# Reordering of the edge-preparation stage: run flags and targets, key and flag stores, record load, and a hold on the dense stream

A Trainium2 kernel in raw Bass, reviewed for correctness before it was run.

## The reference

~~~python
import numpy as np
import jax
import jax.numpy as jnp
def _softmax(x, axis=-1):
    return jax.nn.softmax(x, axis=axis)
def _gelu(x):
    return jax.nn.gelu(x, approximate=True)
def _silu(x):
    return jax.nn.silu(x)
def _sigmoid(x):
    return jax.nn.sigmoid(x)
def _layernorm(x, axis=-1, eps=1e-05):
    m = jnp.mean(x, axis=axis, keepdims=True)
    v = jnp.var(x, axis=axis, keepdims=True)
    return (x - m) / jnp.sqrt(v + eps)
def _scatter_add(tgt, idx, src, axis=0):
    return tgt.at[idx].add(src)
def _segment_sum(src, seg, n):
    return jax.ops.segment_sum(src, seg, n)
kernel_name = 'mk_gnn_preln_d4_gnn_r64_33214a'
def setup_inputs(seed: int=0):
    np.random.seed(seed)
    _w = jnp.asarray
    def _rec_inputs():
        import jax
        import jax.numpy as jnp
        _gk = jax.random.key(seed)
        x = -0.0003713 + 1 * jax.random.normal(jax.random.fold_in(_gk, 1), (100000, 128), jnp.float32)
        src = jax.random.randint(jax.random.fold_in(_gk, 2), (25000,), 0, 100000, jnp.int32)
        dst = jnp.minimum((100000 * jax.random.uniform(jax.random.fold_in(_gk, 3), (25000,)) ** 2.0).astype(jnp.int32), 99999)
        _o = jnp.argsort(dst, stable=True)
        src = src[_o]
        dst = dst[_o]
        edge_attr_4 = -0.00166765 + 0.999426 * jax.random.normal(jax.random.fold_in(_gk, 12), (25000, 4), jnp.float32)
        edge_attr_8 = -0.00016606 + 0.999594 * jax.random.normal(jax.random.fold_in(_gk, 13), (25000, 8), jnp.float32)
        edge_type_8 = jax.random.randint(jax.random.fold_in(_gk, 15), (25000,), 0, 8, jnp.int32)
        edge_weight = jax.random.uniform(jax.random.fold_in(_gk, 16), (25000,), jnp.float32, 0.0, 1)
        node_vec1 = 0.00192408 + 1.00201 * jax.random.normal(jax.random.fold_in(_gk, 17), (100000, 1), jnp.float32)
        node_vec1_n2 = 0.00192408 + 1.00201 * jax.random.normal(jax.random.fold_in(_gk, 18), (100000, 1), jnp.float32)
        return (x, src, dst, edge_attr_4, edge_attr_8, edge_type_8, edge_weight, node_vec1, node_vec1_n2)
    x, src, dst, edge_attr_4, edge_attr_8, edge_type_8, edge_weight, node_vec1, node_vec1_n2 = _rec_inputs()
    def _L0_gnn_setup():
        import jax, jax.numpy as jnp
        import numpy as np
        N_NODES = 100000
        N_EDGES = 50000
        D_IN = 128
        D_OUT = 128
        key = jax.random.key(seed)
        k1, k2, k3, k4, k5, k6 = jax.random.split(key, 6)
        inputs = jax.random.normal(k1, (N_NODES, D_IN), dtype=jnp.float32)
        edge_row = jax.random.randint(k2, (N_EDGES,), 0, N_NODES, dtype=jnp.int32)
        edge_col = jax.random.randint(k3, (N_EDGES,), 0, N_NODES, dtype=jnp.int32)
        edge_weight = jax.random.uniform(k4, (N_EDGES,), dtype=jnp.float32)
        limit = float(np.sqrt(6.0 / (D_IN + D_OUT)))
        weight = jax.random.uniform(k5, (D_IN, D_OUT), minval=-limit, maxval=limit, dtype=jnp.float32)
        bias = jnp.zeros((D_OUT,), dtype=jnp.float32)
        return {'inputs': inputs, 'edge_row': edge_row, 'edge_col': edge_col, 'edge_weight': edge_weight, 'weight': weight, 'bias': bias}
    _L0_gnn_all = _L0_gnn_setup()
    _L0_gnn_in = {k: v for k, v in _L0_gnn_all.items() if k in ('weight', 'bias')}
    del _L0_gnn_all
    def _L1_gnn_setup():
        import jax, jax.numpy as jnp
        import numpy as np
        N = 100000
        E = 25000
        D = 128
        H = 4
        C = D // H
        def leaky(x, slope):
            return jnp.where(x >= 0, x, slope * x)
        key = jax.random.key(seed)
        ks = jax.random.split(key, 12)
        s = 1.0 / np.sqrt(D)
        return {'x': jax.random.normal(ks[0], (N, D), jnp.float32), 'edge_index': jax.random.randint(ks[1], (2, E), 0, N, jnp.int32), 'edge_type': jax.random.randint(ks[2], (E,), 0, 8, jnp.int32), 'W1': jax.random.normal(ks[3], (D, D), jnp.float32) * s, 'b1': jnp.zeros((D,), jnp.float32), 'Wg': jax.random.normal(ks[4], (D, D), jnp.float32) * s, 'att_src': jax.random.normal(ks[5], (1, H, C), jnp.float32) * s, 'att_dst': jax.random.normal(ks[6], (1, H, C), jnp.float32) * s, 'bias_g': jnp.zeros((D,), jnp.float32), 'W2': jax.random.normal(ks[7], (D, D), jnp.float32) * s, 'b2': jnp.zeros((D,), jnp.float32)}
    _L1_gnn_all = _L1_gnn_setup()
    _L1_gnn_in = {k: v for k, v in _L1_gnn_all.items() if k in ('W1', 'b1', 'Wg', 'att_src', 'att_dst', 'bias_g', 'W2', 'b2')}
    del _L1_gnn_all
    def _L2_gnn_setup():
        import jax, jax.numpy as jnp
        import numpy as np
        from jax.ops import segment_sum
        N = 100000
        M = 20000
        E = 25000
        D_IN = 128
        D_OUT = 128
        key = jax.random.key(seed)
        k1, k2, k3, k4, k5, k6 = jax.random.split(key, 6)
        x = jax.random.normal(k1, (N, D_IN), dtype=jnp.float32)
        node_idx = jax.random.randint(k2, (E,), 0, N)
        he_idx = jax.random.randint(k3, (E,), 0, M)
        hyperedge_index = jnp.stack([node_idx, he_idx], axis=0)
        hyperedge_weight = jax.random.uniform(k4, (M,), dtype=jnp.float32)
        W = jax.random.normal(k5, (D_OUT, D_IN), dtype=jnp.float32) / np.sqrt(D_IN)
        b = jax.random.normal(k6, (D_OUT,), dtype=jnp.float32) * 0.01
        return {'x': x, 'hyperedge_index': hyperedge_index, 'hyperedge_weight': hyperedge_weight, 'W': W, 'b': b}
    _L2_gnn_all = _L2_gnn_setup()
    _L2_gnn_in = {k: v for k, v in _L2_gnn_all.items() if k in ('hyperedge_weight', 'W', 'b')}
    del _L2_gnn_all
    def _L3_gnn_setup():
        import jax, jax.numpy as jnp
        import numpy as np
        N = 25000
        E = 6250
        MUL = 32
        NSC = 8
        HID = 64
        WNUM = 4 * MUL
        NUM_NEIGH = 16.0
        INV_SQRT3 = 1.0 / np.sqrt(3.0)
        key = jax.random.key(seed)
        ks = jax.random.split(key, 13)
        return {'node_input': jax.random.normal(ks[0], (N, 4 * MUL), jnp.float32), 'node_attr_input': jax.random.normal(ks[1], (N, 1), jnp.float32), 'node_attr_output': jax.random.normal(ks[2], (N, 1), jnp.float32), 'edge_src': jax.random.randint(ks[3], (E,), 0, N), 'edge_dst': jax.random.randint(ks[4], (E,), 0, N), 'edge_attr': jax.random.normal(ks[5], (E, 4), jnp.float32), 'edge_scalar_attr': jax.random.normal(ks[6], (E, NSC), jnp.float32), 'w1_s': jax.random.normal(ks[7], (MUL, MUL), jnp.float32), 'w1_v': jax.random.normal(ks[8], (MUL, MUL), jnp.float32), 'Wfc1': jax.random.normal(ks[9], (NSC, HID), jnp.float32), 'Wfc2': jax.random.normal(ks[10], (HID, WNUM), jnp.float32), 'w2_s': jax.random.normal(ks[11], (2, MUL, MUL), jnp.float32), 'w2_v': jax.random.normal(ks[12], (2, MUL, MUL), jnp.float32)}
    _L3_gnn_all = _L3_gnn_setup()
    _L3_gnn_in = {k: v for k, v in _L3_gnn_all.items() if k in ('w1_s', 'w1_v', 'Wfc1', 'Wfc2', 'w2_s', 'w2_v')}
    del _L3_gnn_all
    return {'x': x, 'src': src, 'dst': dst, 'edge_attr_4': edge_attr_4, 'edge_attr_8': edge_attr_8, 'edge_type_8': edge_type_8, 'edge_weight': edge_weight, 'node_vec1': node_vec1, 'node_vec1_n2': node_vec1_n2, 'L0_gnn_weight': _L0_gnn_in['weight'], 'L0_gnn_bias': _L0_gnn_in['bias'], 'L1_gnn_W1': _L1_gnn_in['W1'], 'L1_gnn_b1': _L1_gnn_in['b1'], 'L1_gnn_Wg': _L1_gnn_in['Wg'], 'L1_gnn_att_src': _L1_gnn_in['att_src'], 'L1_gnn_att_dst': _L1_gnn_in['att_dst'], 'L1_gnn_bias_g': _L1_gnn_in['bias_g'], 'L1_gnn_W2': _L1_gnn_in['W2'], 'L1_gnn_b2': _L1_gnn_in['b2'], 'L2_gnn_hyperedge_weight': _L2_gnn_in['hyperedge_weight'], 'L2_gnn_W': _L2_gnn_in['W'], 'L2_gnn_b': _L2_gnn_in['b'], 'L3_gnn_w1_s': _L3_gnn_in['w1_s'], 'L3_gnn_w1_v': _L3_gnn_in['w1_v'], 'L3_gnn_Wfc1': _L3_gnn_in['Wfc1'], 'L3_gnn_Wfc2': _L3_gnn_in['Wfc2'], 'L3_gnn_w2_s': _L3_gnn_in['w2_s'], 'L3_gnn_w2_v': _L3_gnn_in['w2_v']}
def reference(x, src, dst, edge_attr_4, edge_attr_8, edge_type_8, edge_weight, node_vec1, node_vec1_n2, L0_gnn_weight, L0_gnn_bias, L1_gnn_W1, L1_gnn_b1, L1_gnn_Wg, L1_gnn_att_src, L1_gnn_att_dst, L1_gnn_bias_g, L1_gnn_W2, L1_gnn_b2, L2_gnn_hyperedge_weight, L2_gnn_W, L2_gnn_b, L3_gnn_w1_s, L3_gnn_w1_v, L3_gnn_Wfc1, L3_gnn_Wfc2, L3_gnn_w2_s, L3_gnn_w2_v):
    import jax
    import jax.numpy as jnp
    def _L0_gnn_ref(inputs, edge_row, edge_col, edge_weight, weight, bias):
        import jax, jax.numpy as jnp
        import numpy as np
        N_NODES = 100000
        N_EDGES = 50000
        D_IN = 128
        D_OUT = 128
        support = inputs @ weight
        messages = edge_weight[:, None] * support[edge_col]
        out = jax.ops.segment_sum(messages, edge_row, num_segments=N_NODES)
        return out + bias
    def _L1_gnn_ref(x, edge_index, edge_type, W1, b1, Wg, att_src, att_dst, bias_g, W2, b2):
        import jax, jax.numpy as jnp
        import numpy as np
        N = 100000
        E = 25000
        D = 128
        H = 4
        C = D // H
        def leaky(x, slope):
            return jnp.where(x >= 0, x, slope * x)
        x = leaky(x, 0.01) @ W1.T + b1
        h = (x @ Wg.T).reshape(N, H, C)
        a_src = jnp.sum(h * att_src, axis=-1)
        a_dst = jnp.sum(h * att_dst, axis=-1)
        src, dst = (edge_index[0], edge_index[1])
        alpha = leaky(a_src[src] + a_dst[dst], 0.2)
        amax = jax.ops.segment_max(alpha, dst, num_segments=N)
        amax = jnp.where(jnp.isfinite(amax), amax, 0.0)
        ex = jnp.exp(alpha - amax[dst])
        denom = jax.ops.segment_sum(ex, dst, num_segments=N)
        coeff = ex / (denom[dst] + 1e-16)
        msg = h[src] * coeff[:, :, None]
        out = jax.ops.segment_sum(msg, dst, num_segments=N)
        out = out.reshape(N, H * C) + bias_g
        out = leaky(out, 0.01) @ W2.T + b2
        return out
    def _L2_gnn_ref(x, hyperedge_index, hyperedge_weight, W, b):
        import jax, jax.numpy as jnp
        import numpy as np
        from jax.ops import segment_sum
        N = 100000
        M = 20000
        E = 25000
        D_IN = 128
        D_OUT = 128
        node_idx = hyperedge_index[0]
        he_idx = hyperedge_index[1]
        num_nodes = x.shape[0]
        num_he = hyperedge_weight.shape[0]
        d_e = segment_sum(jnp.ones_like(he_idx, dtype=x.dtype), he_idx, num_segments=num_he)
        d_e = jnp.clip(d_e, 1.0, None)
        d_v = segment_sum(hyperedge_weight[he_idx], node_idx, num_segments=num_nodes)
        d_v = jnp.clip(d_v, 1.0, None)
        d_v_inv_sqrt = d_v ** (-0.5)
        x_prime = x * d_v_inv_sqrt[:, None]
        he_feat = segment_sum(x_prime[node_idx], he_idx, num_segments=num_he)
        he_feat = he_feat * (hyperedge_weight / d_e)[:, None]
        out = segment_sum(he_feat[he_idx], node_idx, num_segments=num_nodes)
        out = out * d_v_inv_sqrt[:, None]
        return out @ W.T + b
    def _L3_gnn_ref(node_input, node_attr_input, node_attr_output, edge_src, edge_dst, edge_attr, edge_scalar_attr, w1_s, w1_v, Wfc1, Wfc2, w2_s, w2_v):
        import jax, jax.numpy as jnp
        import numpy as np
        N = 25000
        E = 6250
        MUL = 32
        NSC = 8
        HID = 64
        WNUM = 4 * MUL
        NUM_NEIGH = 16.0
        INV_SQRT3 = 1.0 / np.sqrt(3.0)
        n = node_input.shape[0]
        xs = node_input[:, :MUL]
        xv = node_input[:, MUL:].reshape(n, MUL, 3)
        a = node_attr_input[:, 0]
        inv1 = 1.0 / np.sqrt(MUL * 1.0)
        xs1 = jnp.einsum('nu,n,uw->nw', xs, a, w1_s) * inv1
        xv1 = jnp.einsum('nui,n,uw->nwi', xv, a, w1_v) * inv1
        h = jax.nn.silu(edge_scalar_attr @ Wfc1 * (1.0 / np.sqrt(NSC)))
        w = (h @ Wfc2 * (1.0 / np.sqrt(HID))).reshape(-1, 4, MUL)
        es = xs1[edge_src]
        ev = xv1[edge_src]
        ys = edge_attr[:, 0]
        yv = edge_attr[:, 1:4]
        m0 = w[:, 0] * es * ys[:, None]
        m3 = w[:, 3] * jnp.einsum('eui,ei->eu', ev, yv) * INV_SQRT3
        m1 = w[:, 1][:, :, None] * es[:, :, None] * yv[:, None, :]
        m2 = w[:, 2][:, :, None] * ev * ys[:, None, None]
        ne = m0.shape[0]
        edge_features = jnp.concatenate([m0, m3, m1.reshape(ne, 3 * MUL), m2.reshape(ne, 3 * MUL)], axis=1)
        mid = jax.ops.segment_sum(edge_features, edge_dst, num_segments=n)
        mid = mid / np.sqrt(NUM_NEIGH)
        b = node_attr_output[:, 0]
        inv2 = 1.0 / np.sqrt(2.0 * MUL)
        s0 = mid[:, :MUL]
        s1 = mid[:, MUL:2 * MUL]
        v1 = mid[:, 2 * MUL:2 * MUL + 3 * MUL].reshape(n, MUL, 3)
        v2 = mid[:, 2 * MUL + 3 * MUL:].reshape(n, MUL, 3)
        out_s = (jnp.einsum('nu,n,uw->nw', s0, b, w2_s[0]) + jnp.einsum('nu,n,uw->nw', s1, b, w2_s[1])) * inv2
        out_v = (jnp.einsum('nui,n,uw->nwi', v1, b, w2_v[0]) + jnp.einsum('nui,n,uw->nwi', v2, b, w2_v[1])) * inv2
        return jnp.concatenate([out_s, out_v.reshape(n, 3 * MUL)], axis=1)
    edge_index = jnp.stack([src, dst])
    h = jnp.maximum(_layernorm(x, axis=-1), 0.0)
    x = x + _L0_gnn_ref(h, src, dst, edge_weight, L0_gnn_weight, L0_gnn_bias)
    h = jnp.maximum(_layernorm(x, axis=-1), 0.0)
    x = x + _L1_gnn_ref(h, edge_index, edge_type_8, L1_gnn_W1, L1_gnn_b1, L1_gnn_Wg, L1_gnn_att_src, L1_gnn_att_dst, L1_gnn_bias_g, L1_gnn_W2, L1_gnn_b2)
    h = jnp.maximum(_layernorm(x, axis=-1), 0.0)
    x = x + _L2_gnn_ref(h, edge_index, L2_gnn_hyperedge_weight, L2_gnn_W, L2_gnn_b)
    h = jnp.maximum(_layernorm(x, axis=-1), 0.0)
    x = x + _L3_gnn_ref(h, node_vec1, node_vec1_n2, src, dst, edge_attr_4, edge_attr_8, L3_gnn_w1_s, L3_gnn_w1_v, L3_gnn_Wfc1, L3_gnn_Wfc2, L3_gnn_w2_s, L3_gnn_w2_v)
    return x
_drawn_inputs = setup_inputs
def setup_inputs(seed=0):
    import zlib
    import numpy as np
    out = dict(_drawn_inputs(seed))
    spreads = {'L0_gnn_bias': (0.0, 0.1),
     'L1_gnn_b1': (0.0, 0.282),
     'L1_gnn_bias_g': (0.0, 0.1),
     'L1_gnn_b2': (0.0, 0.1)}
    factors = {'L1_gnn_att_src': 7.991, 'L1_gnn_att_dst': 8.0, 'L2_gnn_b': 5.152}
    for name, (base, spread) in spreads.items():
        noise = np.random.default_rng([zlib.crc32(name.encode()), seed]).standard_normal(out[name].shape)
        drawn = base * np.exp(spread * noise) if base else spread * noise
        out[name] = jnp.asarray(drawn.astype(out[name].dtype))
    for name, factor in factors.items():
        out[name] = (out[name] * factor).astype(out[name].dtype)
    return out
~~~

## The kernel before

This version passed the check below.

Parts that the change does not touch are left out, as marked.

~~~python
import math
from contextlib import ExitStack
import concourse.bass as bass
from concourse import mybir
N, E, D = 100000, 25000, 128
M = 20000
H, C = 4, 32
MUL, NSC, HID = 32, 8, 64
P = 128
TILES = math.ceil(E / P)
EP = TILES * P
F = 256
LANES = EP // F
GROUP = 4
NG = TILES // GROUP
GE = GROUP * P
UNROLL = 4
ROW = 132
COL_A, COL_B, COL_HW, COL_DV = 128, 129, 130, 131
SPARE = UNROLL * GROUP * P
TABLE = N + 1 + SPARE
REC = 16
R_SRC, R_DST, R_W, R_LAST, R_A4, R_A8 = 0, 1, 2, 3, 4, 8
RING = 2 * UNROLL
LOG = 15
MID = N // 2
HIGH = math.ceil(M / P)
WEIGHTS_AT = 3
RUNS_AT = 5
LEAST = 256
BIG_NUM = 1.0e30
EPS = 1e-5
PER_LANE = N // P
CHUNK = 11
NCHUNK = PER_LANE // CHUNK
LEFT = N - PER_LANE * P
XBUF, DBUF = 4, 3
FIRST = 6
LATE = FIRST + 28
AHEAD_CHUNKS = 14
MIDDLE = 45
SIGN = -2147483648
fp32 = mybir.dt.float32
i32 = mybir.dt.int32
bf16 = mybir.dt.bfloat16
class Group:
    def __init__(self, step, place):
        self.step, self.place = step, place
        self.g = step * UNROLL + place
        self.slot = place % 2
    def use(self, slots=2):
        return self.step * (UNROLL // slots) + self.place // slots
    def before(self, n=1):
        carry = -((self.place - n) // UNROLL)
# ... lines 55 to 61 left out
class Slots:
    def __init__(self, sems, loops, before=None):
        self.sems, self.loops, self.start = sems, dict(loops), {}
        self.made = before or [0] * len(sems)
        self.n = len(sems)
        total = 0
        for name, amount in loops:
# ... lines 69 to 72 left out
    def wait(self, eng, name, G):
        k = G.place % self.n
        base = self.start[name] * len(range(k, NG, self.n)) + self.made[k]
        eng.wait_ge(self.sems[k], (G.use(self.n) + 1) * self.loops[name] + base)
    def wait_all(self, eng, name):
        for k in range(self.n):
            eng.wait_ge(self.sems[k], (self.start[name] + self.loops[name]) * len(range(k, NG, self.n)) + self.made[k])
class Order:
    def __init__(self, eng, sem):
# ... lines 82 to 90 left out
def for_groups(eng, body, order=None):
# ... lines 92 to 95 left out
    first = order.off if order else 0
    with eng.Fori(1, NG // UNROLL) as i:
        if order:
            order.base = i * (UNROLL * steady) - UNROLL * steady
# ... lines 100 to 108 left out
def build_gnn(nc, x, src, dst, edge_attr_4, edge_attr_8, edge_weight, node_vec1, node_vec1_n2,
              L0_W, L0_b, W1, b1, Wg, att_src, att_dst, bias_g, W2, b2, hw, L2_W, L2_b,
              w1_s, w1_v, Wfc1, Wfc2, w2_s, w2_v, table):
    ALU = mybir.AluOpType
    ACT = mybir.ActivationFunctionType
    AX = mybir.AxisListType
    rec_raw = nc.dram_tensor("rec_raw", (EP, REC), fp32).ap()
    x_dram = nc.dram_tensor("x_by_edge", (EP, ROW), fp32).ap()
    low_dram = nc.dram_tensor("low_by_edge", (EP,), bf16).ap()
    src_dram = nc.dram_tensor("src_by_edge", (EP,), fp32).ap()
    keys_dram = {k: nc.dram_tensor(f"keys_{k}", (EP + 2,), fp32).ap() for k in ("dst", "src")}
    flags_dram = {k: nc.dram_tensor(f"flags_{k}", (EP,), bf16).ap() for k in ("dst", "clip", "src")}
    he_dram = nc.dram_tensor("he", (EP, D), fp32).ap()
    w_dram = nc.dram_tensor("edge_w", (P, TILES * 2 * D), fp32).ap()
    h_dram = nc.dram_tensor("gat_h", (P, EP), fp32).ap()
    al_dram = nc.dram_tensor("gat_logits", (H, EP), fp32).ap()
    co_dram = nc.dram_tensor("gat_coefficients", (3 * H, EP), bf16).ap()
    d1_dram = nc.dram_tensor("d1", (EP + GE, D), fp32).ap()
    s2_dram = nc.dram_tensor("s2", (EP, D), fp32).ap()
    ctx = ExitStack()
    with ctx:
        def sb(name, shape, dt=fp32):
            return ctx.enter_context(nc.sbuf_tensor(name, shape, dt))
        def sem(name):
            return ctx.enter_context(nc.semaphore(name))
        bank = [ctx.enter_context(nc.psum_tensor(f"bank{k}", [P, 512], fp32)) for k in range(8)]
# ... lines 135 to 190 left out
        XB, NV = 20496, 23529
# ... lines 192 to 198 left out
        EARLY = XB // (GROUP * ROW)
        hw_last = wv_st[:, 95:96]
        worst = wv_st[:, 94:95]
        SC = 2400
# ... lines 203 to 236 left out
        def of_rows(name):
            return recs_in if name == "BY_DST" else rows_in
        def load_unsorted(eng):
            eng.wait_ge(flag_ready, 1)
            return eng.value_load(steps_down[0:1, 0:1], min_val=0, max_val=1)
# ... lines 242 to 249 left out
        R = loop_sems("rec", "taken")
        LOOK = loop_sems("look", "far hot found picked put")
        GCN = loop_sems("gcn", "var dev norm h diag turned chained delta kept")
        GAT = loop_sems("gat", "var dev taken norm h hT hTs hh kept logits")
        MAPS = loop_sems("maps", "step ranked counted signed")
        GATSUM = loop_sems("gatsum", "spread h chained biased z delta kept")
        HYP = loop_sems("hyp", "var dev taken norm h turned chained he hes")
        HYPSUM = loop_sems("hypsum", "onehot placed turned chained delta kept at atT atTs fc fcs w ws wide")
        TP = loop_sems("tp", "taken var dev norm h hT hTs e feat turned chained delta kept")
# ... lines 259 to 335 left out
        SMALL_LOADS = [
# ... lines 337 to 345 left out
        def dense_chunk(eng, seq, n):
            seq.wait_ge(dense_in[n % XBUF], 16 * (n // XBUF + 1))
            if n >= DBUF:
                seq.wait_ge(dense_out[n % DBUF], 16 * (n // DBUF))
# ... lines 350 to 352 left out
            eng.tensor_copy(d_[:, :, COL_HW], rows_at(nvh, n))
            eng.tensor_tensor(d_[:, :, 0:D], x_in[n % XBUF].rearrange("p (r c) -> p r c", c=D),
                              over(wts["C"][:, :], CHUNK), ALU.add).then_inc(dense_sum, 1)
        def rows_of(dram, G):
# ... lines 357 to 373 left out
        def _(sp):
# ... lines 375 to 380 left out
            for to, of in SMALL_LOADS:
                sp.dma_start(to, of).then_inc(weights_in, 16)
            n = len(SMALL_LOADS)
            with nc.allow_non_contiguous_dma(reason="small weights"):
                for h in range(H):
                    sp.dma_start(att[C * h:C * h + C, h:h + 1], att_src[0, h, :].unsqueeze(1)).then_inc(weights_in, 16)
# ... lines 387 to 408 left out
            def load_chunk(n):
                if n >= XBUF:
                    sp.wait_ge(dense_sum, n - XBUF + 1)
                sp.dma_start(x_in[n % XBUF].rearrange("p (r c) -> p r c", c=D), rows_at(lane_rows, n)).then_inc(dense_in[n % XBUF], 16)
            def store_chunk(n):
                sp.wait_ge(dense_sum, n + 1)
                sp.dma_start(rows_at(lane_out, n), dense[n % DBUF]).then_inc(dense_out[n % DBUF], 16)
            sp.dma_start(left_rows[:, 0:D], x[P * PER_LANE:N, :]).then_inc(left_in, 16)
            sp.dma_start(left_rows[:, COL_A:COL_A + 1], node_vec1[P * PER_LANE:N, :]).then_inc(left_in, 16)
            sp.dma_start(left_rows[:, COL_B:COL_B + 1], node_vec1_n2[P * PER_LANE:N, :]).then_inc(left_in, 16)
            for n in range(XBUF):
                load_chunk(n)
            sp.wait_ge(left_sum, 1)
            sp.dma_start(table[P * PER_LANE:N, :], left_rows).then_inc(left_out, 16)
            sp.dma_start(table[N:N + 1, :], zeros[0:1, 0:ROW]).then_inc(left_out, 16)
            sp.dma_start(table[N + 1:TABLE, :].rearrange("(p r) c -> p (r c)", p=P), zeros[:, 0:SPARE // P * ROW]
                         ).then_inc(left_out, 16)
            sp.dma_start(d1_dram[EP:EP + GE, :].rearrange("(p t) c -> p (t c)", t=GROUP), zeros[:, ROW:ROW + GROUP * D]
                         ).then_inc(left_out, 16)
            for n in range(NCHUNK):
                store_chunk(n)
                if n + XBUF < NCHUNK:
                    load_chunk(n + XBUF)
            sp.wait_ge(left_out, 64)
            for k in range(DBUF):
                sp.wait_ge(dense_out[k], 16 * len(range(k, NCHUNK, DBUF)))
            stage_end(sp, 1)
            sp.wait_ge(lanes_free, 1)
            k = keys_dram["dst"]
            sp.dma_start(dl, k[1:EP + 1].rearrange("(q f) -> q f", f=F)).then_inc(lanes_in, 16)
            sp.dma_start(kp[1:LANES, :], k[F + 1 - P:EP + 1 - P].rearrange("(q f) -> q f", f=F)).then_inc(lanes_in, 16)
            for_groups(sp, lambda G: load_flags(sp, G, "src", GCN))
            def load_keys(G):
                if G.from_(UNROLL):
# ... lines 443 to 462 left out
            def body(G):
# ... lines 464 to 467 left out
                sp.dma_start(in_r[G.place], at(h_dram, G, 512)).then_inc(h_in.of(G), 16)
                load_flags(sp, G, "dst", GATSUM)
            for_groups(sp, body)
            stage_end(sp, 5)
# ... lines 472 to 474 left out
            def body(G):
                load_flags(sp, G, "clip", HYP)
                if G.from_(3):
                    store(G.before(3))
# ... lines 479 to 510 left out
        def _(pool):
# ... lines 512 to 561 left out
            def every_group(body):
                for g in range(NG):
                    body(group(g))
            r16 = rec_st.rearrange("p (f c) -> p f c", c=REC)
            g_.memset(r16[:, :, R_LAST], 0.0)
            for k in range(DBUF):
                g_.memset(dense[k][:, :, COL_DV], 0.0)
            pool.wait_ge(dvec_in, 48)
            g_.tensor_copy(nvh, hw_last.broadcast_to([P, PER_LANE])).then_inc(dense_ready, 1)
            unsorted = load_unsorted(pool)
            with pool.If(unsorted > 0):
                pool.wait_ge(raw_stored, 16)
                pool.wait_ge(e_ready, 1)
                by_target = gathers("BY_DST", rec_raw, [idx["e_d"]], R["taken"], REC)
                for g in range(NG):
                    if g:
# ... lines 578 to 581 left out
            for g in range(NG):
                if g >= RING:
                    pool.wait_ge(edge_out[g % RING], 16 * (g // RING))
                for t in range(GROUP):
                    at_ = g * GROUP + t
                    g_.indirect_dma_start(edge_r[g % RING][:, t * ROW:t * ROW + D], None, x,
                                          bass.IndirectOffsetOnAxis(ap=idx["dst_x"][:, at_:at_ + 1], axis=0)
                                          ).then_inc(edge_in[g % RING], 16)
            for k in range(RING):
                pool.wait_ge(edge_out[k], 16 * len(range(k, NG, RING)))
            pool.sem_inc(stage, 1)
            pool.wait_ge(e_ready, 2)
            pool.wait_ge(left_out, 64)
            by_source = gathers("GCN", x_dram, [idx["e_s"]])
            for g in range(EARLY):
                by_source(group(g))
            pool.wait_ge(stage, 5)
            for g in range(EARLY, NG):
                by_source(group(g))
            rows_in.wait_all(pool, "GCN")
            every_group(adds("GCN", idx["add_s"], GCN["kept"]))
            added.wait_all(pool, "GCN")
            stage_end(pool, 2)
            def body(G):
                if G.from_(UNROLL):
                    pool.wait_ge(GAT["taken"], G.g - (UNROLL - 1))
                for of, to in ((idx["src_d"], big[:, G.g * GROUP * ROW:(G.g + 1) * GROUP * ROW]), (idx["dst_d"], rows_r[G.place])):
                    for t in range(GROUP):
                        at_ = G.g * GROUP + t
# ... lines 611 to 616 left out
            stage_end(pool, 5)
            every_group(gathers("HYP", d1_dram, [idx["run_d"]], HYP["taken"], D, in_r))
            stage_end(pool, 6)
            take = gathers("HYPSUM", he_dram, [idx["last_s"]], HYPSUM["turned"], D)
            add = adds("HYPSUM", idx["add_s"], HYPSUM["kept"], dl4h_r)
            def body(G):
                take(G)
# ... lines 624 to 629 left out
            stage_end(pool, 7)
            take = gathers("TP", s2_dram, [idx["sum_s"]], TP["taken"], D, in_r)
            add = adds("TP", idx["add_d"], TP["kept"])
            late = 6
            def body(G):
# ... lines 635 to 643 left out
        def _(pe):
            T = nc.tensor
# ... lines 646 to 654 left out
            col_blocks = lambda ap, b: ap[:, b::2]
            def carries(n, row):
                asked_next()
                T.transpose(bank[1][0:n, 0:LANES], ends[:, 0:n], ident[0:LANES, 0:LANES])
                T.transpose(bank[1][0:n, LANES:2 * LANES], endz[:, 0:n], ident[0:LANES, 0:LANES]).then_inc(answered, 1)
                asked_next()
                T.transpose(bank[1][0:LANES, 256:256 + n], row[0:n, :], ident[0:n, 0:n]).then_inc(answered, 1)
            fwd_row, bwd_row = run[:, 0:LANES], run[:, 1:LANES + 1]
            pe.wait_ge(consts_ready, 2)
            asked_next()
            T.matmul(bank[1][0:1, 0:P], worst, ident[:, :], start=True, stop=True).then_inc(answered, 1)
            def sort_transposes(after=lambda j: None):
# ... lines 667 to 674 left out
                flip_blocks(sort_b[0], lane_blocks, P, P)
            def to_cols(ap):
                asked_next()
                for b in range(2):
                    last = T.transpose(bank[0][:, b * LANES:(b + 1) * LANES], ap[:, b * P:(b + 1) * P], ident[0:LANES, 0:LANES])
                last.then_inc(answered, 1)
            unsorted = load_unsorted(pe)
            before = count[0]
            with pe.If(unsorted > 0):
                sort_transposes()
                asked_next()
                for b in range(2):
                    last = T.transpose(bank[0][0:LANES, b * P:(b + 1) * P],
                                       rec[:, :].rearrange("p (t c) -> p t c", c=REC)[:, b::2, R_SRC], ident[:, :])
                last.then_inc(answered, 1)
            with pe.If(unsorted < 1):
                pe.wait_ge(asked, count[0])
                pe.sem_inc(answered, count[0] - before)
            to_cols(keyl)
            pe.wait_ge(weights_in, 16 * N_WEIGHTS)
            asked_next()
            for k, w in enumerate(("Wg", "W2", "L2")):
                T.transpose(bank[0][:, k * P:(k + 1) * P], wts[w][:, :], ident[:, :])
            T.matmul(bank[1][:, 0:8], wts["Wg"][:, :], att[:, :], start=True, stop=True).then_inc(answered, 1)
            asked_next()
            T.matmul(bank[1][:, 128:256], wts["lbgB"][:, :], wts["W2T"][:, :], start=True, stop=True)
            T.matmul(bank[0][:, 0:128], wts["W1"][:, :], wts["WgT"][:, :], start=True, stop=True)
            T.matmul(bank[0][:, 128:136], wts["W1"][:, :], attw[:, :], start=True, stop=True)
            T.matmul(bank[0][0:H, 136:137], attw[:, 0:H], cols[:, 0:1], start=True, stop=False)
            T.matmul(bank[0][0:H, 136:137], attw[:, H:2 * H], cols[:, 0:1], start=False, stop=True)
            T.matmul(bank[0][:, 256:257], wts["WgT"][:, :], cols[:, 0:1], start=True, stop=True).then_inc(answered, 1)
            to_cols(fa)
            to_cols(fb)
            asked_next()
            T.transpose(bank[0][:, 0:P], hw_a, ident[:, :])
            T.transpose(bank[0][:, P:HIGH], hw_b, ident[0:HIGH - P, 0:HIGH - P]).then_inc(answered, 1)
            carries(1, bwd_row)
            to_cols(fa)
            carries(1, fwd_row)
            to_cols(fa)
            def find(g):
                pe.wait_ge(LOOK["hot"], g + 1)
                if g >= 3:
                    pe.wait_ge(LOOK["picked"], g - 2)
                for t in range(GROUP):
                    last = T.matmul(bank[2 + 2 * (g % 3) + t // 2][:, t % 2 * F:t % 2 * F + HIGH],
                                    hot_r[g % 2][:, t * P:(t + 1) * P], hw_t, start=True, stop=True)
                last.then_inc(LOOK["found"], 1)
            def find_two(j):
                find(FIRST + 2 * j)
                find(FIRST + 2 * j + 1)
            for g in range(FIRST):
                find(g)
            sort_transposes(find_two)
            for g in range(LATE, NG):
                find(g)
            to_cols(fa)
            carries(1, bwd_row)
            to_cols(fa)
            stage_end(pe, 1)
            def turn_tiles(G, S, of, out):
                if G.from_(2):
                    pe.wait_ge(S["chained"], G.g - 1)
                for t in range(GROUP):
                    last = T.transpose(out[:, t * P:(t + 1) * P], of[:, t * P:(t + 1) * P], ident[:, :])
# ... lines 740 to 945 left out
        def _(act):
            S_ = nc.scalar
            act.wait_ge(pads_ready, 1)
            full, rest = E // F, E % F
            even = full // 16 * 16
            for to, of in ((src_i, src), (dst_i, dst)):
                act.dma_start(to[0:even, :], of[0:even * F].rearrange("(q f) -> q f", f=F)).then_inc(ids_in, 16)
                act.dma_start(to[even:full, :], of[even * F:full * F].rearrange("(q f) -> q f", f=F)).then_inc(ids_in, 16)
                act.dma_start(to[full:full + 1, 0:rest], of[full * F:E].unsqueeze(0)).then_inc(ids_in, 16)
            full, rest = (E - 1) // F, (E - 1) % F
            act.dma_start(next_i[0:even, :], dst[1:even * F + 1].rearrange("(q f) -> q f", f=F)).then_inc(ids_in, 16)
            act.dma_start(next_i[even:full, :], dst[even * F + 1:full * F + 1].rearrange("(q f) -> q f", f=F)).then_inc(ids_in, 16)
            act.dma_start(next_i[full:full + 1, 0:rest], dst[full * F + 1:E].unsqueeze(0)).then_inc(ids_in, 16)
            full, rest = E // F, E % F
            act.wait_ge(pads_ready, 2)
# ... lines 961 to 968 left out
            def exchange_keys(which, n_keys, n_done):
                act.wait_ge(keys_ready, n_keys)
                k = keys_dram[which]
                act.dma_start(k[1:EP + 1].rearrange("(q f) -> q f", f=F), keyl).then_inc(keys_stored, 16)
                act.dma_start(k[0:1].unsqueeze(0), edge_mark[0:1, 0:1]).then_inc(keys_stored, 16)
                act.dma_start(k[EP + 1:EP + 2].unsqueeze(0), edge_mark[0:1, 1:2]).then_inc(keys_stored, 16)
                act.wait_ge(keys_stored, 48 * n_done + 16 * (n_done - 1))
            def neighbours(which, n):
                k = keys_dram[which]
                act.dma_start(prevl, k[0:EP].rearrange("(q f) -> q f", f=F)).then_inc(keys_in, 16)
                act.dma_start(nextl, k[2:EP + 2].rearrange("(q f) -> q f", f=F)).then_inc(keys_in, 16)
                act.wait_ge(keys_in, 32 * n)
            unsorted = load_unsorted(act)
            with act.If(unsorted < 1):
                exchange_keys("dst", 1, 1)
                neighbours("dst", 1)
            act.wait_ge(ids_in, 16 * 9)
            act.wait_ge(raw_in, 16 * 9)
            act.wait_ge(dense_ready, 1)
            r16 = rec_st.rearrange("p (f c) -> p f c", c=REC)
            S_.copy(r16[:, :, R_SRC], src_i)
            S_.copy(r16[:, :, R_DST], dst_i)
# ... lines 991 to 993 left out
            act.wait_ge(rec_ready, 1)
            act.dma_start(rec_raw.rearrange("(q f) c -> q (f c)", f=F), rec_st[0:LANES, :]).then_inc(raw_stored, 16)
            act.wait_ge(raw_stored, 16)
            def keep_records(name, to, n):
                def body(G):
                    of_rows(name).wait(act, name, G)
                    plain(act)
                    S_.copy(cols4(to, G, 4 * n).rearrange("p (t c) -> p t c", c=n),
                           rows_r[G.place][:, 0:4 * REC].rearrange("p (t c) -> p t c", c=REC)[:, :, 0:n]
                           ).then_inc(R["taken"], 1)
                for_groups(act, body)
            with act.If(unsorted > 0):
                keep_records("BY_DST", rec, REC)
                act.wait_ge(R["taken"], NG)
                act.sem_inc(raw_stored, 16)
                exchange_keys("dst", 1, 1)
                neighbours("dst", 1)
            with act.If(unsorted < 1):
                act.dma_start(rec[:, :].rearrange("p (t c) -> p t c", c=REC),
                              rec_raw.rearrange("(t p) c -> p t c", p=P)).then_inc(raw_stored, 16)
            def store_flags(which, n):
                act.wait_ge(flags_ready, n)
                act.dma_start(flags_dram[which].rearrange("(q f) -> q f", f=F), same[which]).then_inc(flags_stored, 16)
            act.wait_ge(src_ready, 1)
            act.dma_start(src_dram.rearrange("(q f) -> q f", f=F), key_f[0:LANES, :]).then_inc(keys_stored, 16)
            act.wait_ge(keys_stored, 64)
            store_flags("dst", 1)
            store_flags("clip", 2)
            act.wait_ge(flags_ready, 3)
            act.dma_start(low_dram.rearrange("(q f) -> q f", f=F), low_l).then_inc(flags_stored, 16)
            act.wait_ge(flags_stored, 48)
            def load_low(G):
                part = low_dram[bass.ds(G.g * GE, GE)] if not isinstance(G.g, int) else low_dram[G.g * GE:(G.g + 1) * GE]
                act.dma_start(low_r[G.place], part.partition_broadcast(P)).then_inc(flags_at.of(G), 16)
            def hot(G):
                flags_at.wait(act, "LOOK", G)
                S_.activation(far_r[G.slot], low_r[G.place], ACT.Abs, bias=row_no).then_inc(LOOK["far"], 1)
                act.wait_ge(LOOK["far"], G.g + 1)
                if G.from_(2):
                    act.wait_ge(LOOK["found"], G.g - 1)
                S_.activation(hot_r[G.slot], far_r[G.slot], ACT.Relu, scale=-1.0, bias=ones_col).then_inc(LOOK["hot"], 1)
            def put(g):
                act.wait_ge(LOOK["picked"], g + 1)
                if g >= RING:
                    act.wait_ge(edge_out[g % RING], 16 * (g // RING))
                S_.copy(edge_r[g % RING].rearrange("p (t c) -> p t c", c=ROW)[:, :, D:ROW],
                        edge_c[:, g * GROUP:(g + 1) * GROUP, :]).then_inc(LOOK["put"], 1)
                act.wait_ge(LOOK["put"], g + 1)
                act.wait_ge(edge_in[g % RING], 64 * (g // RING + 1))
                act.dma_start(rows_of(x_dram, group(g)), edge_r[g % RING].rearrange("p (t c) -> p t c", c=ROW)
                              ).then_inc(edge_out[g % RING], 16)
            for g in range(UNROLL):
                load_low(group(g))
            for g in range(NG + UNROLL):
                if g < NG:
                    hot(group(g))
                    if g + UNROLL < NG:
                        load_low(group(g + UNROLL))
                if g >= UNROLL:
                    put(g - UNROLL)
            exchange_keys("src", 3, 2)
            neighbours("src", 2)
            store_flags("src", 4)
            act.wait_ge(flags_stored, 64)
            act.wait_ge(raw_stored, 32)
            stage_end(act, 1)
            def deviations(G, S, tiles):
                act.wait_ge(S["var"], G.g + 1)
                s = small[G.slot]
                S_.activation(s[:, 104:104 + tiles], s[:, 81:81 + 2 * tiles:2], ACT.Sqrt, bias=eps_col[:, :]
                             ).then_inc(S["dev"], 1)
            def norm(G, S, v, h, tiles, stat):
                act.wait_ge(S["norm"], G.g + 1)
# ... lines 1067 to 1134 left out
            stage_end(act, 3)
            act.dma_start(keyl, keys_dram["dst"][1:EP + 1].rearrange("(q f) -> q f", f=F)).then_inc(keys_in, 16)
            act.dma_start(prevl, keys_dram["dst"][0:EP].rearrange("(q f) -> q f", f=F)).then_inc(keys_in, 16)
            act.dma_start(nextl, keys_dram["dst"][2:EP + 2].rearrange("(q f) -> q f", f=F)).then_inc(keys_in, 16)
            act.dma_start(alb.rearrange("q (h f) -> q h f", h=H), al_dram.rearrange("h (q f) -> q h f", f=F)).then_inc(keys_in, 16)
            act.wait_ge(keys_in, 32 * 2 + 64)
# ... lines 1141 to 1245 left out
        def _(dve):
            V = nc.vector
# ... lines 1248 to 1270 left out
            link(V.tensor_tensor(gray, gray, pos[:, :], ALU.bitwise_xor))
            def to_int(ap):
                return ap.bitcast(i32)
            def turn_signs(k):
# ... lines 1275 to 1323 left out
            def unpack(edge_idx, n):
                link(V.tensor_scalar(to_int(tmp_g)[:, 0:TILES], to_int(sort_a[0])[:, 0:TILES], (1 << LOG) - 1, None,
                                     ALU.bitwise_and))
                V.tensor_scalar(edge_idx[:, :], to_int(tmp_g)[:, 0:TILES], float(EP - 1), None, ALU.min).then_inc(e_ready, 1)
                s_i = to_int(sort_b[0])[0:LANES, :]
                link(V.tensor_scalar(to_int(tmp_f)[0:LANES, :], s_i, LOG, 0xffff, ALU.logical_shift_right, ALU.bitwise_and))
# ... lines 1330 to 1332 left out
                link(V.tensor_tensor(fa, fa, fb, ALU.mult))
                V.tensor_scalar(keyl, fa, float(MID), None, ALU.add).then_inc(keys_ready, 1)
                dve.wait_ge(keys_ready, n)
            def to_cols(ins, out):
                ask(ins)
                link(V.tensor_copy(out.rearrange("p (q b) -> p b q", b=2),
                                   bank[0][:, 0:TILES].rearrange("p (b q) -> p b q", b=2)))
            def run_flags(k_, p_, n_, kind):
                done(V.tensor_tensor(sprev, k_, p_, ALU.is_equal))
                if kind:
                    V.tensor_tensor(same[kind], k_, p_, ALU.is_equal).then_inc(flags_ready, 1)
                done(V.tensor_tensor(snext, k_, n_, ALU.is_equal))
                done(V.tensor_scalar(eqp, k_, p_[:, 0:1], None, ALU.is_equal))
                done(V.tensor_scalar(eqn, k_, n_[:, F - 1:F], None, ALU.is_equal))
                link(V.tensor_tensor(isl, k_, n_, ALU.not_equal))
            def carries(n, ends_of, z_of, op1, op0, initial, forward):
                link(V.tensor_copy(ends[:, 0:n], ends_of))
                ask(V.tensor_copy(endz[:, 0:n], z_of.broadcast_to([LANES, n])))
# ... lines 1351 to 1372 left out
            def spread_last(v, out, n):
# ... lines 1374 to 1380 left out
                need(order.off)
            def targets(add_idx):
                link(V.tensor_tensor(fa, keyl, trash, ALU.subtract))
                link(V.tensor_tensor(fa, fa, isl, ALU.mult))
                to_cols(V.tensor_tensor(fa, fa, trash, ALU.add), add_idx[:, :])
            def dense_steps(first, last):
                for n in range(first, last):
                    dense_chunk(V, dve, n)
            def dense_left():
# ... lines 1390 to 1393 left out
                V.tensor_tensor(left_rows[:, 0:D], left_rows[:, 0:D], wts["C"][0:LEFT, :], ALU.add).then_inc(left_sum, 1)
            unsorted = load_unsorted(dve)
            start, start_asked = order.off, count[0]
            with dve.If(unsorted > 0):
                sort(key_f)
                unpack(idx["e_d"], 1)
                dve.wait_ge(R["taken"], NG)
                done(V.memset(key_f, float(N)))
                ask(V.memset(tmp_g[:, 0:1], 0.0))
                link(V.tensor_copy(key_f[0:LANES, :], bank[0][0:LANES, 0:F]))
            with dve.If(unsorted < 1):
                link_, order.off = order.off, start
                V.tensor_copy(keyl, key_f[0:LANES, :]).then_inc(keys_ready, 1)
                dve.wait_ge(keys_ready, 1)
                done(V.tensor_copy(key_f, src_i))
# ... lines 1409 to 1411 left out
                order.off = link_
            to_cols(V.tensor_copy(fb, keyl), key_col["dst"][:, :])
            link(V.tensor_scalar(idx["dst_x"][:, :], key_col["dst"][:, :], float(N - 1), None, ALU.min))
            dve.sem_inc(src_ready, 1)
            rec3 = rec[:, :].rearrange("p (t c) -> p t c", c=REC)
            def prepare_weights():
                dve.wait_ge(weights_in, 16 * N_WEIGHTS)
# ... lines 1419 to 1443 left out
            def meanwhile(k):
                if k == WEIGHTS_AT:
                    prepare_weights()
                    dve.wait_ge(dvec_in, 48)
                    dense_left()
                if 6 <= k <= 8:
                    if k == 6:
                        dve.wait_ge(raw_stored, 32)
                        link(V.tensor_copy(edge_c[:, :, 0], rec3[:, :, R_W]))
                    pick(picks[1])
                    pick(picks[1] + 1)
                    picks[1] += 2
                if k >= 9:
                    if k == 9:
                        dve.wait_ge(dense_ready, 1)
                        dve.wait_ge(biases_ready, 1)
                        dve.wait_ge(dvec_in, 80)
                    dense_steps(2 * (k - 9), 2 * (k - 9) + 2)
                if k != RUNS_AT:
                    return
                dve.wait_ge(keys_in, 32)
                run_flags(keyl, prevl, nextl, "dst")
                link(V.tensor_scalar(to_int(posf), pos[0:LANES, :], SPARE - 1, None, ALU.bitwise_and))
                link(V.tensor_scalar(trash, to_int(posf), float(N + 1), None, ALU.add))
                link(V.tensor_copy(posf, pos[0:LANES, :]))
                targets(idx["add_d"])
                link(V.tensor_scalar(clprev, prevl, float(M - 1), None, ALU.min))
                link(V.tensor_scalar(clnext, nextl, float(M - 1), None, ALU.min))
                V.tensor_scalar(clipl, keyl, float(M - 1), None, ALU.min).then_inc(keys_ready, 1)
                dve.wait_ge(keys_ready, 2)
                run_flags(clipl, clprev, clnext, "clip")
                v_i, high_i = to_int(clprev), to_int(clnext)
                link(V.tensor_copy(v_i, clipl))
                done(V.memset(ones_col, 1.0))
                done(V.tensor_scalar(to_int(row_no), pos[:, 0:1], 8, None, ALU.logical_shift_right))
                done(V.memset(edge_c.rearrange("p t c -> p (t c)"), 0.0))
                link(V.tensor_scalar(high_i, v_i, 7, None, ALU.logical_shift_right))
                done(V.tensor_scalar(row_no, to_int(row_no), -1.0, None, ALU.mult))
                link(V.tensor_scalar(v_i, v_i, P - 1, None, ALU.bitwise_and))
                V.tensor_copy(low_l, v_i).then_inc(flags_ready, 1)
                to_cols(V.tensor_copy(fb, high_i), high_col)
                link(V.tensor_scalar(to_int(found[0]), pos[:, 0:HIGH], F - 1, None, ALU.bitwise_and))
                ask(V.tensor_copy(iota_h, to_int(found[0])))
                link(V.tensor_copy(hw_t, bank[0][:, 0:HIGH]))
                link(V.tensor_tensor(fa, posf, isl, ALU.mult))
                spread_last(fa, fb, 1)
                to_cols(V.tensor_copy(fa, fb), last_col[:, :])
                done(V.tensor_copy(edge_c[:, :, 1], last_col[:, :]))
                link(V.tensor_scalar(fb, keyl, float(M), None, ALU.is_lt))
                run_sums(fb, fa, 1)
                to_cols(V.tensor_copy(clnext, fa), cnt_col[:, :])
            picks = [0, 0]
            def pick(g):
                dve.wait_ge(LOOK["found"], g + 1)
                need(order.off)
                for t in range(GROUP):
                    at_ = g * GROUP + t
                    ins = V.scalar_tensor_tensor(found[t], iota_h, high_col[:, at_:at_ + 1],
                                                 bank[2 + 2 * (g % 3) + t // 2][:, t % 2 * F:t % 2 * F + HIGH],
                                                 ALU.is_equal, ALU.mult, accum_out=edge_c[:, at_, 2:3])
                    if t < GROUP - 1:
                        done(ins)
                ins.then_inc(LOOK["picked"], 1)
                dve.wait_ge(LOOK["picked"], g + 1)
# ... lines 1508 to 1514 left out
            assert picks[1] == LATE
            dve.wait_ge(keys_stored, 48)
            unpack(idx["e_s"], 3)
            for g in range(LATE, NG):
                pick(g)
                dense_chunk(V, dve, AHEAD_CHUNKS + g - LATE)
            dense_steps(AHEAD_CHUNKS + NG - LATE, MIDDLE)
            dve.wait_ge(raw_stored, 32)
            link(V.tensor_copy(idx["src_d"][:, :], rec3[:, :, R_SRC]))
            link(V.tensor_copy(idx["dst_d"][:, :], rec3[:, :, R_DST]))
            dve.wait_ge(keys_in, 64)
            run_flags(keyl, prevl, nextl, "src")
            targets(idx["add_s"])
            link(V.tensor_tensor(fa, posf, isl, ALU.mult))
            spread_last(fa, fb, 1)
            to_cols(V.tensor_copy(fa, fb), last_col[:, :])
            dense_steps(MIDDLE, NCHUNK)
            stage_end(dve, 1)
# ... lines 1533 to 1884 left out
N_WEIGHTS = 15 + 2 * H + 1 + 3 + 2 * 4
_INS = ["x", "src", "dst", "edge_attr_4", "edge_attr_8", "edge_weight", "node_vec1", "node_vec1_n2",
# ... lines 1887 to 1890 left out
def kernel(**inputs):
# ... lines 1892 to 1897 left out
    for name in _INS:
        a = _np.ascontiguousarray(inputs[name])
        arrays[f"in_{name}_dram"] = a
        args.append(nc.dram_tensor(f"in_{name}_dram", a.shape, _mybir.dt.from_np(a.dtype), kind="ExternalInput").ap())
    args.append(nc.dram_tensor("out_0_dram", (TABLE, ROW), _mybir.dt.float32, kind="ExternalOutput").ap())
# ... lines 1903 to 1906 left out
~~~

## The change

The change shortens the path to the hyperedge-weight lookup. The clipped-key flags and low keys are produced first, at sort step 4, while the run counts and the "dst" flags and targets are spread over steps 6 and 7. The record load moves from the Activation queue to the SP queue, and Activation no longer stops for the `src_dram` store, which GpSimd now waits for before its early gathers. SP also holds the dense loads from chunk 30 until all edge rows are stored, so that the edge traffic goes first.

~~~diff
--- before.py
+++ after.py
@@ -25,9 +25,9 @@
 LOG = 15
 MID = N // 2
 HIGH = math.ceil(M / P)
 WEIGHTS_AT = 3
-RUNS_AT = 5
+RUNS_AT = 4
 LEAST = 256
 BIG_NUM = 1.0e30
 EPS = 1e-5
 PER_LANE = N // P
@@ -38,8 +38,9 @@
 FIRST = 6
 LATE = FIRST + 28
 AHEAD_CHUNKS = 14
 MIDDLE = 45
+HELD = 30
 SIGN = -2147483648
 fp32 = mybir.dt.float32
 i32 = mybir.dt.int32
 bf16 = mybir.dt.bfloat16
@@ -424,10 +425,18 @@
             sp.dma_start(table[N + 1:TABLE, :].rearrange("(p r) c -> p (r c)", p=P), zeros[:, 0:SPARE // P * ROW]
                          ).then_inc(left_out, 16)
             sp.dma_start(d1_dram[EP:EP + GE, :].rearrange("(p t) c -> p (t c)", t=GROUP), zeros[:, ROW:ROW + GROUP * D]
                          ).then_inc(left_out, 16)
+            unsorted = load_unsorted(sp)
+            with sp.If(unsorted < 1):
+                sp.wait_ge(raw_stored, 16)
+                sp.dma_start(rec[:, :].rearrange("p (t c) -> p t c", c=REC),
+                             rec_raw.rearrange("(t p) c -> p t c", p=P)).then_inc(raw_stored, 16)
             for n in range(NCHUNK):
                 store_chunk(n)
+                if n + XBUF == HELD:
+                    for k in range(RING):
+                        sp.wait_ge(edge_out[k], 16 * len(range(k, NG, RING)))
                 if n + XBUF < NCHUNK:
                     load_chunk(n + XBUF)
             sp.wait_ge(left_out, 64)
             for k in range(DBUF):
@@ -590,8 +599,9 @@
             for k in range(RING):
                 pool.wait_ge(edge_out[k], 16 * len(range(k, NG, RING)))
             pool.sem_inc(stage, 1)
             pool.wait_ge(e_ready, 2)
+            pool.wait_ge(keys_stored, 64)
             pool.wait_ge(left_out, 64)
             by_source = gathers("GCN", x_dram, [idx["e_s"]])
             for g in range(EARLY):
                 by_source(group(g))
@@ -702,17 +712,14 @@
             T.matmul(bank[0][:, 128:136], wts["W1"][:, :], attw[:, :], start=True, stop=True)
             T.matmul(bank[0][0:H, 136:137], attw[:, 0:H], cols[:, 0:1], start=True, stop=False)
             T.matmul(bank[0][0:H, 136:137], attw[:, H:2 * H], cols[:, 0:1], start=False, stop=True)
             T.matmul(bank[0][:, 256:257], wts["WgT"][:, :], cols[:, 0:1], start=True, stop=True).then_inc(answered, 1)
-            to_cols(fa)
             to_cols(fb)
             asked_next()
             T.transpose(bank[0][:, 0:P], hw_a, ident[:, :])
             T.transpose(bank[0][:, P:HIGH], hw_b, ident[0:HIGH - P, 0:HIGH - P]).then_inc(answered, 1)
             carries(1, bwd_row)
             to_cols(fa)
-            carries(1, fwd_row)
-            to_cols(fa)
             def find(g):
                 pe.wait_ge(LOOK["hot"], g + 1)
                 if g >= 3:
                     pe.wait_ge(LOOK["picked"], g - 2)
@@ -722,10 +729,17 @@
                 last.then_inc(LOOK["found"], 1)
             def find_two(j):
                 find(FIRST + 2 * j)
                 find(FIRST + 2 * j + 1)
-            for g in range(FIRST):
-                find(g)
+            find(0)
+            find(1)
+            carries(1, fwd_row)
+            to_cols(fa)
+            find(2)
+            find(3)
+            to_cols(fa)
+            find(4)
+            find(5)
             sort_transposes(find_two)
             for g in range(LATE, NG):
                 find(g)
             to_cols(fa)
@@ -1007,22 +1021,17 @@
                 act.wait_ge(R["taken"], NG)
                 act.sem_inc(raw_stored, 16)
                 exchange_keys("dst", 1, 1)
                 neighbours("dst", 1)
-            with act.If(unsorted < 1):
-                act.dma_start(rec[:, :].rearrange("p (t c) -> p t c", c=REC),
-                              rec_raw.rearrange("(t p) c -> p t c", p=P)).then_inc(raw_stored, 16)
             def store_flags(which, n):
                 act.wait_ge(flags_ready, n)
                 act.dma_start(flags_dram[which].rearrange("(q f) -> q f", f=F), same[which]).then_inc(flags_stored, 16)
             act.wait_ge(src_ready, 1)
             act.dma_start(src_dram.rearrange("(q f) -> q f", f=F), key_f[0:LANES, :]).then_inc(keys_stored, 16)
-            act.wait_ge(keys_stored, 64)
-            store_flags("dst", 1)
-            store_flags("clip", 2)
-            act.wait_ge(flags_ready, 3)
+            store_flags("clip", 1)
+            act.wait_ge(flags_ready, 2)
             act.dma_start(low_dram.rearrange("(q f) -> q f", f=F), low_l).then_inc(flags_stored, 16)
-            act.wait_ge(flags_stored, 48)
+            act.wait_ge(flags_stored, 32)
             def load_low(G):
                 part = low_dram[bass.ds(G.g * GE, GE)] if not isinstance(G.g, int) else low_dram[G.g * GE:(G.g + 1) * GE]
                 act.dma_start(low_r[G.place], part.partition_broadcast(P)).then_inc(flags_at.of(G), 16)
             def hot(G):
@@ -1050,8 +1059,10 @@
                     if g + UNROLL < NG:
                         load_low(group(g + UNROLL))
                 if g >= UNROLL:
                     put(g - UNROLL)
+                if g == 2 * RING:
+                    store_flags("dst", 3)
             exchange_keys("src", 3, 2)
             neighbours("src", 2)
             store_flags("src", 4)
             act.wait_ge(flags_stored, 64)
@@ -1452,8 +1463,12 @@
                         link(V.tensor_copy(edge_c[:, :, 0], rec3[:, :, R_W]))
                     pick(picks[1])
                     pick(picks[1] + 1)
                     picks[1] += 2
+                    if k == 6:
+                        runs_counted()
+                    if k == 7:
+                        run_targets()
                 if k >= 9:
                     if k == 9:
                         dve.wait_ge(dense_ready, 1)
                         dve.wait_ge(biases_ready, 1)
@@ -1461,13 +1476,9 @@
                     dense_steps(2 * (k - 9), 2 * (k - 9) + 2)
                 if k != RUNS_AT:
                     return
                 dve.wait_ge(keys_in, 32)
-                run_flags(keyl, prevl, nextl, "dst")
-                link(V.tensor_scalar(to_int(posf), pos[0:LANES, :], SPARE - 1, None, ALU.bitwise_and))
-                link(V.tensor_scalar(trash, to_int(posf), float(N + 1), None, ALU.add))
                 link(V.tensor_copy(posf, pos[0:LANES, :]))
-                targets(idx["add_d"])
                 link(V.tensor_scalar(clprev, prevl, float(M - 1), None, ALU.min))
                 link(V.tensor_scalar(clnext, nextl, float(M - 1), None, ALU.min))
                 V.tensor_scalar(clipl, keyl, float(M - 1), None, ALU.min).then_inc(keys_ready, 1)
                 dve.wait_ge(keys_ready, 2)
@@ -1488,11 +1499,17 @@
                 link(V.tensor_tensor(fa, posf, isl, ALU.mult))
                 spread_last(fa, fb, 1)
                 to_cols(V.tensor_copy(fa, fb), last_col[:, :])
                 done(V.tensor_copy(edge_c[:, :, 1], last_col[:, :]))
+            def runs_counted():
                 link(V.tensor_scalar(fb, keyl, float(M), None, ALU.is_lt))
                 run_sums(fb, fa, 1)
                 to_cols(V.tensor_copy(clnext, fa), cnt_col[:, :])
+            def run_targets():
+                run_flags(keyl, prevl, nextl, "dst")
+                link(V.tensor_scalar(to_int(fb), pos[0:LANES, :], SPARE - 1, None, ALU.bitwise_and))
+                link(V.tensor_scalar(trash, to_int(fb), float(N + 1), None, ALU.add))
+                targets(idx["add_d"])
             picks = [0, 0]
             def pick(g):
                 dve.wait_ge(LOOK["found"], g + 1)
                 need(order.off)
~~~

## The check

The check is the build for the chip, then a run in the instruction-level simulator with its race detector on. The run must end, and the outputs must be finite and agree with the reference within bounds. The ways it can end:

A. it passes
B. a data race: two accesses to the same memory (SBUF, PSUM or DRAM) that nothing orders, a PSUM bank conflict among them
C. a semaphore race: a wait that different increments can meet, or an increment or clear that is not ordered with a wait and can change what the wait sees
D. deadlock or hang: instructions wait on each other for ever, whether the build finds the cycle, the simulator stops, or the run times out
E. NaN or inf turns up in an output or on the way
F. wrong values: finite, but they differ from the reference by more than the check allows
G. a read of memory that was never written or still holds another tile's data, or an access out of bounds
H. the build refuses the kernel: no space, an operand or instruction that the hardware rules do not allow, or a check of the builder such as low-precision accumulation
I. the chip stops the program with an error

## The review, before the run

**`keys_stored`, the least trusted place.** Its increments all come from Activation's DMAs.
- `exchange_keys("dst", 1, 1)` issues three DMAs, reaching 48, and Activation waits for 48.
- The `src_dram` store from `key_f` then adds 16, reaching 64.
- `exchange_keys("src", 3, 2)` issues three more, reaching 112, and waits for 112.

The old code waited for 64 right after the `src_dram` store, so every later increment was ordered behind it. That wait is gone, and GpSimd has a new one, `pool.wait_ge(keys_stored, 64)`.

Does anything force the `src_dram` store to land before the "src" key stores are issued? Those need `keys_ready` 3 from `unpack(idx["e_s"], 3)`. Vector precedes that only with `dve.wait_ge(keys_stored, 48)`, which the first three DMAs meet. Activation's `flags_stored` and `LOOK` waits concern other semaphores.

Does GpSimd's wait come before the "src" stores? No. GpSimd first waits for every `edge_out`. Activation issues the "src" stores straight after the last `put`, without waiting for GpSimd. So 48 plus one "src" key store also makes 64.

The Trainium skill's DMA page says completion is not FIFO per issuing engine, and that DMAs in flight on one semaphore can satisfy each other's waits. The threshold 64 therefore does not name one DMA. The `src_dram` store will in practice have landed long before, but no line on Activation waits for `keys_stored` 64. Later readers of `src_dram` are safe, because 112 is the full total.

**Vector against TensorE requests.** At step 4 Vector asks for `high_col`, the `hw` transposes, the backward carries and `last_col`. TensorE has `to_cols(fb)`, the transposes, `carries(1, bwd_row)`, `to_cols(fa)`. Step 6 is picks 0 and 1, forward carries, one `to_cols(fa)`. Step 7 is picks 2 and 3, one `to_cols(fa)`. Step 8 is picks 4 and 5. TensorE's new sequence matches one for one. `find(3)` needs `picked` 1, `find(4)` needs 2 and `find(5)` needs 3; all are available in time. Finds use banks 2 to 7; carries and columns use banks 0 and 1.

**`flags_ready` and `flags_stored`.** Flags become clip 1, low 2, dst 3, src 4, as the waits expect. The stores give 32 after clip and low, and 64 after all four. The "dst" store at `g == 2 * RING` follows `put(12)`, which needs a pick made after step 7, so it adds no cycle.

**`raw_stored`.** SP waits for 16 and its load brings 32; in the unsorted branch Activation adds the 16. Vector's wait for 32 is at step 6, while SP is gated by `left_sum` at step 3. There is no cycle. SP now reads `steps_down` later than the other engines do; its allocation is not shown, a small doubt.

**`HELD`.** SP stops at n = 26, after `store_chunk(26)` and load 29. With NG = 49, pick 48 comes before dense chunk 28, which needs load 28 and store 25, both already issued. The last `put` can therefore finish, and the hold ends.

**Buffers.** `trash` is computed through `fb` instead of `posf`, and `fb` is dead there. `posf` keeps the positions for `spread_last`. `prevl` and `nextl` are overwritten only after `keys_ready` 3. The clip flags must now survive from step 4 to step 6. If they shared sort scratch the counts would be wrong; nothing shown says they do. Arithmetic, shapes and dtypes are otherwise unchanged.

Chances: A 26%, B 9%, C 50%, D 4%, E 1%, F 5%, G 2%, H 2%, I 1%.

Forecast: C.

## The result

The version failed with a semaphore race.

~~~text
SemaphoreRace: Pool (I-2400) waits for semaphore $124 keys_stored >= 64, which can be met by Activation (I-10217) (incremented it to 64) and also by Activation (I-10806) (incremented it to 112): on hardware the wait may pass after either.
~~~

## The repair

A later version passed the same check. Against the failing version:

~~~diff
--- before.py
+++ after.py
@@ -594,19 +594,18 @@
                 for t in range(GROUP):
                     at_ = g * GROUP + t
                     g_.indirect_dma_start(edge_r[g % RING][:, t * ROW:t * ROW + D], None, x,
                                           bass.IndirectOffsetOnAxis(ap=idx["dst_x"][:, at_:at_ + 1], axis=0)
                                           ).then_inc(edge_in[g % RING], 16)
             for k in range(RING):
                 pool.wait_ge(edge_out[k], 16 * len(range(k, NG, RING)))
             pool.sem_inc(stage, 1)
             pool.wait_ge(e_ready, 2)
-            pool.wait_ge(keys_stored, 64)
             pool.wait_ge(left_out, 64)
             by_source = gathers("GCN", x_dram, [idx["e_s"]])
             for g in range(EARLY):
                 by_source(group(g))
             pool.wait_ge(stage, 5)
             for g in range(EARLY, NG):
                 by_source(group(g))
             rows_in.wait_all(pool, "GCN")
             every_group(adds("GCN", idx["add_s"], GCN["kept"]))
@@ -1056,18 +1055,19 @@
             for g in range(NG + UNROLL):
                 if g < NG:
                     hot(group(g))
                     if g + UNROLL < NG:
                         load_low(group(g + UNROLL))
                 if g >= UNROLL:
                     put(g - UNROLL)
                 if g == 2 * RING:
                     store_flags("dst", 3)
+                    act.wait_ge(keys_stored, 64)
             exchange_keys("src", 3, 2)
             neighbours("src", 2)
             store_flags("src", 4)
             act.wait_ge(flags_stored, 64)
             act.wait_ge(raw_stored, 32)
             stage_end(act, 1)
             def deviations(G, S, tiles):
                 act.wait_ge(S["var"], G.g + 1)
                 s = small[G.slot]
~~~

## Which parts matter

Each of these was run through the same check:

- only the part of the repair at lines 603 to 603 (from `pool.wait_ge(keys_stored, 64)`) of the failing version: passed the check
- only the part of the repair at lines 1065 to 1065 (from `exchange_keys("src", 3, 2)`) of the failing version: passed the check

## Why

**The fault.** In the code shown, `keys_stored` is raised only by Activation's DMAs, 16 each. The three stores of `exchange_keys("dst", 1, 1)` take it to 48. Activation waits for 48 there, so nothing later can stand in for those three. The `src_dram` store from `key_f` adds 16, and the three stores of `exchange_keys("src", 3, 2)` add 48 more, so the full total is 112.

The old version had `act.wait_ge(keys_stored, 64)` directly after the `src_dram` store. That kept the "src" key stores behind its landing. The change deletes this line and gives GpSimd `pool.wait_ge(keys_stored, 64)` instead.

Program order on Activation then orders only the issue of the `src_dram` store and the "src" stores, not their completion. The "src" exchange waits for `keys_ready` 3, which comes from `unpack(idx["e_s"], 3)`. Vector reaches that behind `dve.wait_ge(keys_stored, 48)`, which the first three stores already meet. None of the lines shown on that path requires 64.

The sum 48 + 16 = 64 can therefore be made by the `src_dram` store, or by one "src" key store. To the race detector, GpSimd's waits for every `edge_out` do not exclude the second case. They come after all the puts, and Activation goes on to the "src" exchange straight after its last put.

The message says this. One Activation increment took the counter to 64 and another to 112, and either can meet Pool's wait. In the code's order the increment to 64 is the `src_dram` store's, and those up to 112 belong to the "src" exchange. Why the tool names 112 rather than 80 or 96 is not settled, nor is which of the three stores it is.

**The repair.** It has two parts, and each alone passed the check.

- Adding `act.wait_ge(keys_stored, 64)` after `store_flags("dst", 3)` restores the missing order. Activation cannot issue the "src" key stores until the fourth increment is complete. At that point 64 can only mean the first four DMAs, so GpSimd's wait has one meaning even if it is kept. This cures the cause.
- Removing `pool.wait_ge(keys_stored, 64)` takes away the wait that could be met in two ways. No wait for `keys_stored` 64 is then left in the code shown. The run with this part alone passed with the race detector on, so no access was found that needed the wait. On that evidence it is a sufficient repair for this check and does not merely hide a reported memory race. With this part alone, no line shown waits for `keys_stored` 64 before GpSimd's early gathers.

Together the two parts still put that count before GpSimd's early gathers by another route. With NG = 49 and RING = 8, the new wait stands at g = 16, after put(12). The puts of groups 13 to 48 follow it on Activation. GpSimd waits for the full `edge_out` counts, so it goes on only after Activation has seen 64.

Neither part touches the moved run flags, the new TensorE order, SP's record load or the `HELD` wait. All of these stay in both passing variants.

What the Pool wait was to protect is not settled. Whether `key_f` shares memory with the destinations of the early gathers lies in lines left out.

## On a chip

By the Trainium skill's page "DMA: Bandwidth & Descriptors", DMAs in flight that share one semaphore can fill each other's counts. Nothing shown makes wrong data follow here: the variant without GpSimd's wait for 64 passed with the race detector on, and the `src_dram` store is issued long before the "src" stores.

## The review in hindsight

The review was right in letter and mechanism. The deciding step was to add up `keys_stored` DMA by DMA (48, 64, 112) and then ask "Does anything force the `src_dram` store to land before the "src" key stores are issued?" It traced that path through `keys_ready` 3 back to `dve.wait_ge(keys_stored, 48)` and found that 48 is already met without the `src_dram` store. It also checked that GpSimd does not hold the "src" stores back.

One statement went further than the code shown. "Later readers of `src_dram` are safe, because 112 is the full total" assumes that those readers stand behind the wait for 112, and the readers are not printed. The verdict does not depend on it.

The review did not ask whether GpSimd's early gathers need the wait at all. The run with that wait removed found no race.

## What to carry to other kernels

When a change removes a wait from an engine that issues several DMAs on one semaphore, list every later increment of that semaphore. For each threshold still waited for, check that those increments cannot be issued before the intended ones have landed. Issue order on one queue does not do this; a wait by the issuing engine for that semaphore's full count so far, placed before the next batch, does. Moving such a wait to the consumer alone can leave its threshold open to later DMAs.
